# A change to a kernel

A Trainium2 kernel in raw Bass. Each change is traced through the code before it is run; then its result is given, and at the end why.

## The inputs

The reference program's inputs, by name, type and shape:

~~~text
x: float32 [4, 256, 128]
ctx_512: float32 [4, 256, 64]
L0_attn_in_w_cls: float32 [384, 128]
L0_attn_in_b_cls: float32 [384]
L0_attn_out_w_cls: float32 [128, 128]
L0_attn_out_b_cls: float32 [128]
L0_attn_in_w_loc: float32 [384, 128]
L0_attn_in_b_loc: float32 [384]
L0_attn_out_w_loc: float32 [128, 128]
L0_attn_out_b_loc: float32 [128]
L0_xattn_Wk: float32 [128, 128]
L0_xattn_bk: float32 [128]
L0_xattn_Wq: float32 [128, 128]
L0_xattn_bq: float32 [128]
L0_xattn_Wv: float32 [128, 128]
L0_xattn_bv: float32 [128]
L0_xattn_Wck: float32 [64, 128]
L0_xattn_bck: float32 [128]
L0_xattn_Wcq: float32 [128, 128]
L0_xattn_bcq: float32 [128]
L0_xattn_Wcv: float32 [64, 128]
L0_xattn_bcv: float32 [128]
L0_xattn_Wp: float32 [128, 128]
L0_xattn_bp: float32 [128]
L0_ffn_norm_weight: float32 [128]
L0_ffn_router_weight: float32 [16, 128]
L0_ffn_router_bias: float32 [16]
L0_ffn_fc1_weight: float32 [16, 512, 128]
L0_ffn_fc1_bias: float32 [16, 512]
L0_ffn_fc2_weight: float32 [16, 128, 512]
L0_ffn_fc2_bias: float32 [16, 128]
L1_attn_w_ln_z: float32 [128, 128]
L1_attn_b_ln_z: float32 [128]
L1_attn_w_dt: float32 [128, 128]
L1_attn_b_dt: float32 [128]
L1_attn_w_y: float32 [128, 128]
L1_attn_b_y: float32 [128]
L1_attn_w_yact: float32 [128, 128]
L1_attn_b_yact: float32 [128]
L1_attn_h0: float32 [128]
L1_attn_w_fc: float32 [512, 128]
L1_attn_b_fc: float32 [512]
L1_attn_w_fcact: float32 [512, 128]
L1_attn_b_fcact: float32 [512]
L1_attn_w_out: float32 [128, 512]
L1_attn_b_out: float32 [128]
L1_attn_g_sio: float32 [128]
L1_attn_g_ffn: float32 [128]
L1_xattn_Wq: float32 [128, 128]
L1_xattn_bq: float32 [128]
L1_xattn_Wk: float32 [64, 128]
L1_xattn_bk: float32 [128]
L1_xattn_Wv: float32 [64, 128]
L1_xattn_bv: float32 [128]
L1_xattn_Wo: float32 [128, 128]
L1_xattn_bo: float32 [128]
L1_ffn_Wr: float32 [128, 8]
L1_ffn_W1: float32 [8, 128, 192]
L1_ffn_W2: float32 [8, 192, 128]
L1_ffn_W3: float32 [8, 128, 192]
~~~

## The kernel

This version passes the check below. Parts that the changes do not touch are left out, as marked.

~~~python
import concourse.bass as bass
from concourse import mybir
from contextlib import ExitStack
F32 = mybir.dt.float32
BF16 = mybir.dt.bfloat16
U32 = mybir.dt.uint32
ALU = mybir.AluOpType
ACT = mybir.ActivationFunctionType
AX = mybir.AxisListType
BATCH, SEQ, D = 4, 256, 128
CTX_D = 64
HEADS, HD = 16, 8
WIN = 16
P = 128
TILES = BATCH * SEQ // P
TOK = BATCH * SEQ
QT = SEQ // P
E0, F0 = 16, 512
CAP = TOK // E0
PAIRS = E0 // 2
FT = F0 // P
E1, F1 = 8, 192
HT = E1 * F1 // P
# ... lines 24 to 27 left out
LN_EPS, MOE_EPS, RMS_EPS = 1e-5, 1e-5, 1e-6
# ... lines 29 to 55 left out
def memory(nc, ctx):
# ... lines 57 to 61 left out
    def sb(name, shape, dt=F32):
        return ctx.enter_context(nc.sbuf_tensor(name, shape, dt))
    m.sb = sb
# ... lines 65 to 78 left out
    m.arena = sb("arena", [P, 20480])
    a = m.arena
    bf = lambda lo, n: a[:, lo:lo + n].bitcast(BF16)
# ... lines 82 to 86 left out
    m.ident = sb("ident", [P, P])
    m.identb = sb("identb", [P, P], BF16)
# ... lines 89 to 92 left out
    m.eps = sb("eps", [P, 4])
# ... lines 94 to 101 left out
    m.hid = sb("hid", [P, 2, 512])
# ... lines 103 to 106 left out
    m.stats = sb("stats", [P, TILES, 6])
    m.mv = sb("mv", [P, TILES, 2])
    m.rstd = sb("rstd", [P, TILES])
    m.veps = sb("veps", [P, TILES])
# ... lines 111 to 122 left out
def chain(engine, sem):
    count = [0]
    def link(ins):
        count[0] += 1
        ins.then_inc(sem, 1)
        engine.wait_ge(sem, count[0])
    return link
def prelude(nc, m, dram):
    with ExitStack() as ctx:
        m.pre_sems = []
        def sem(n):
            m.pre_sems.append(nc.alloc_semaphore("pre_" + n))
            return m.pre_sems[-1]
        sb = lambda n, s, d=F32: ctx.enter_context(nc.sbuf_tensor("pre_" + n, s, d))
        in_w, in_x, in_c, in_fc, in_res = sem("in_w"), sem("in_x"), sem("in_c"), sem("in_fc"), sem("in_res")
        fc_in = m.fc_loaded
        const, dchain, achain = sem("const"), sem("dchain"), sem("achain")
        s_k, s_ke, s_v, s_ve, s_q, s_qe, s_sc, s_nm, s_ex, s_pn = [sem(n) for n in (
            "k", "ke", "v", "ve", "q", "qe", "sc", "nm", "ex", "pn")]
        s_pt, s_pte, s_cx, s_cxe, s_o = [sem(n) for n in ("pt", "pte", "cx", "cxe", "o")]
        scaled = sem("scaled")
# ... lines 144 to 156 left out
        B = m.bank
# ... lines 158 to 173 left out
        def _(pool):
# ... lines 175 to 181 left out
            def select(t, keep, fill, base, cm, pattern):
                step(g.affine_select(out=t, in_=t, compare_op=keep, fill=fill, base=base,
                                     pattern=pattern, channel_multiplier=cm))
# ... lines 185 to 215 left out
        def _(pe):
# ... lines 217 to 222 left out
            t.matmul(B[4][:, 0:BATCH], w128(m, "cls_q"), m.xT[0][:, 0:TOK:SEQ], start=True, stop=True).then_inc(s_q, 1)
# ... lines 224 to 232 left out
            for i in range(TILES):
                t.transpose(B[7][:, i * HEADS:(i + 1) * HEADS], pc[:, i // 2, (i % 2) * P:(i % 2 + 1) * P],
                            m.ident[0:HEADS, 0:HEADS]).then_inc(s_pt, 1)
# ... lines 236 to 246 left out
        def _(act):
# ... lines 248 to 262 left out
            s.copy(rd[:, :], den[:, :]).then_inc(s_ex, 1)
        @block.vector
        def _(dve):
# ... lines 266 to 269 left out
            v.tensor_tensor(qblk[:, :, :], hmask[:, :].unsqueeze(1).broadcast_to([P, BATCH, HEADS]),
                            q4[:, :].unsqueeze(2).broadcast_to([P, BATCH, HEADS]), ALU.mult).then_inc(s_qe, 1)
            dve.wait_ge(in_c, 32)
            for c in range(2):
                dve.wait_ge(s_v, 4 * c + 4)
                v.tensor_tensor(vc[:, 4 * c:4 * c + 4, :], B[2 + c][:, :].rearrange("p (t e) -> p t e", e=D),
                                row(m, "cls_v").unsqueeze(1).broadcast_to([P, 4, D]), ALU.add).then_inc(s_ve, 1)
# ... lines 277 to 284 left out
            v.tensor_tensor(pc[:, :, :], pc[:, :, :], negm[:, :].unsqueeze(2).broadcast_to([HEADS, BATCH, SEQ]),
                            ALU.mult).then_inc(s_pn, 1)
# ... lines 287 to 291 left out
            v.tensor_reduce(cc[:, :], cx[:, :, :], AX.X, ALU.add).then_inc(s_cxe, 1)
# ... lines 293 to 311 left out
def attention_pipeline(nc, m, jobs, tag, max_banks):
# ... lines 313 to 315 left out
    B = m.bank
# ... lines 317 to 330 left out
    with ExitStack() as ctx:
        sem = lambda n: m.ctx.enter_context(nc.semaphore(tag + n))
        m0_full, m0_read, m1_full, m1_read = sem("m0_full"), sem("m0_read"), sem("m1_full"), sem("m1_read")
        stack = [sem(f"stack{i}") for i in range(3)]
        shift = [sem(f"shift{i}") for i in range(3)]
        high_in, split, v_in = sem("high_in"), sem("split"), sem("v_in")
        max_mm, max_read, scores, exps, pv_done = sem("max_mm"), sem("max_read"), sem("scores"), sem("exps"), sem("pv_done")
        nm_split, nm_rem, nmT_in = sem("nm_split"), sem("nm_rem"), sem("nmT_in")
        ot_in, y_ready, yT_in, x1_ready, x1T_in = sem("ot_in"), sem("y_ready"), sem("yT_in"), sem("x1_ready"), sem("x1T_in")
        dchain, res_ready, var_ready, rstd_ready, veps_ready = sem("dchain"), sem("res_ready"), sem("var_ready"), sem("rstd_ready"), sem("veps_ready")
        cleared, ones_in = sem("cleared"), sem("ones_in")
# ... lines 342 to 355 left out
        def _(sp):
            for n, j in enumerate(jobs):
# ... lines 358 to 366 left out
                parts = m.qkl[n % 2]
                terms = [(0, 0), (0, 1), (0, 2), (1, 0), (1, 1), (2, 0)]
                for part in range(3):
                    if part:
                        sp.wait_ge(split, 3 * n + (1 if part == 1 else 3))
                    for term, (ql, kl) in enumerate(terms):
                        rows = slice(HD * term, HD * term + HD)
                        if ql == part:
                            sp.dma_start(q[rows, :, :], parts[:, part, 0:SEQ]).then_inc(stack[buf], 16)
                        if kl == part:
                            sp.dma_start(k[rows, :, :], parts[:, part, SEQ:2 * SEQ]).then_inc(stack[buf], 16)
# ... lines 378 to 382 left out
        def _(pool):
            g = nc.gpsimd
            g.memset(m.arena[32:64, 6144:12288], 0.0).then_inc(cleared, 1)
            g.memset(m.arena[64:68, 6144:12288], BF16_ONES).then_inc(cleared, 1)
            pool.wait_ge(cleared, 4)
            for slot in range(slots):
                n = at(slot, S_SPLIT)
                if n is not None:
                    j = jobs[n]
                    pool.wait_ge(high_in, n + 1)
                    src, parts = m.qk32[n % 2], m.qkl[n % 2]
                    g.tensor_tensor(parts[:, 1, :], src[:, :], parts[:, 0, :], ALU.subtract).then_inc(split, 1)
                    pool.wait_ge(split, 3 * n + 1)
                    g.tensor_tensor(m.rem[:, :], src[:, :], parts[:, 0, :], ALU.subtract).then_inc(split, 1)
                    pool.wait_ge(split, 3 * n + 2)
                    g.tensor_tensor(parts[:, 2, :], m.rem[:, :], parts[:, 1, :], ALU.subtract).then_inc(split, 1)
                    pool.wait_ge(split, 3 * n + 3)
                    if j.out:
# ... lines 401 to 403 left out
                        g.tensor_tensor(m.xres[:, t, :], j.out["x"][:, t, :],
                                        row(m, j.out["bias"]).unsqueeze(1).broadcast_to([P, QT, D]),
                                        ALU.add).then_inc(res_ready, 1)
                        pool.wait_ge(res_ready, out_no[n] + 1)
                n = at(slot, S_SHIFT - 2)
                if n is not None:
# ... lines 410 to 412 left out
                    x, parts = m.nmax[n % 2], m.nml[n % 2]
                    g.tensor_copy(parts[:, :, 0:HEADS], x[:, :, :]).then_inc(nm_split, 1)
                    pool.wait_ge(nm_split, 2 * n + 1)
                    g.tensor_tensor(parts[:, :, HEADS:2 * HEADS], x[:, :, :], parts[:, :, 0:HEADS],
                                    ALU.subtract).then_inc(nm_split, 1)
                    pool.wait_ge(nm_split, 2 * n + 2)
                n = at(slot, S_OUT + 2)
                if n is not None and jobs[n].out:
                    i = out_no[n]
                    pool.wait_ge(var_ready, i + 1)
                    g.tensor_scalar(m.veps[:, 0:QT], m.mv[:, 0:QT, 1], LN_EPS, None, ALU.add).then_inc(veps_ready, 1)
                    pool.wait_ge(veps_ready, i + 1)
                    g.tensor_tensor(m.rstd[:, 0:QT], m.veps[:, 0:QT], m.eps[:, 0:1].broadcast_to([P, QT]),
                                    ALU.pow).then_inc(rstd_ready, 1)
                    pool.wait_ge(rstd_ready, i + 1)
        @block.tensor
        def _(pe):
            t = nc.tensor
            for slot in range(slots):
# ... lines 432 to 463 left out
                if n is not None:
# ... lines 465 to 468 left out
                    for k in range(QT):
                        lo = j.b * SEQ + k * P
# ... lines 471 to 480 left out
                if n is not None:
# ... lines 482 to 484 left out
                    for q in range(QT):
                        for g in range(2):
                            c = 2 * q + g
                            ins = t.transpose(M0[:, c * P:(c + 1) * P], m.ot[:, g, q * P:(q + 1) * P], m.ident[:, :])
                    ins.then_inc(m0_full, 1)
                n = at(slot, S_YT)
                if n is not None and jobs[n].out:
# ... lines 492 to 494 left out
                    for q in range(QT):
                        ins = t.transpose(M0[:, q * P:(q + 1) * P], m.y[n % 2][:, q, :], m.ident[:, :])
                    ins.then_inc(m0_full, 1)
                n, r = inside(slot, S_MAX)
                if n is not None and r < len(jobs[n].units):
# ... lines 500 to 518 left out
                    if j.kind == CAUSAL:
                        ins = t.matmul(out[:, :, w - P:w], m.identb[:, :], m.causal_qk[:, 0:nh, :],
                                       start=False, stop=True, skip_group_check=True)
                    if j.kind == LOCAL:
                        ins = t.matmul(out, m.identb[:, :], m.local_qk[:, qt, :, :],
# ... lines 524 to 526 left out
                if n is not None:
# ... lines 528 to 535 left out
                    for k, (q0, q1) in enumerate(QSPAN[j.kind]):
# ... lines 537 to 540 left out
                    if j.kind == CAUSAL:
                        ins = t.matmul(bank[:, :].rearrange("p (k c) -> p k c", k=2)[:, :, 0:P], m.identb[:, :],
                                       m.causal_kq[:, :, :], start=False, stop=True, skip_group_check=True)
                    if j.kind == LOCAL:
                        ins = t.matmul(bank[:, 0:o].rearrange("p (k c) -> p k c", k=2), m.identb[:, :],
# ... lines 546 to 548 left out
                if n is not None and r % 4 == 0:
# ... lines 550 to 557 left out
                    for k, (q0, q1) in enumerate(QSPAN[j.kind]):
                        cuts = [q0, q1] if k == 0 or g % 2 or j.kind != LOCAL else [q0, QSPAN[j.kind][0][1], q1]
                        o0 = sum(b - a for a, b in QSPAN[j.kind][:k])
                        for a, b in zip(cuts, cuts[1:]):
                            for i in range(4):
                                h = 4 * g + i
                                lo = (g // 2) * SEQ
                                ins = t.matmul(PV[n % len(PV)][32 * i:32 * i + 32, lo + a:lo + b],
# ... lines 566 to 570 left out
        def _(act):
            s = nc.scalar
            for slot in range(slots):
                n = at(slot, S_QKE)
                if n is not None:
                    j = jobs[n]
                    act.wait_ge(m0_full, m0_no["qk", n] + 1)
                    if n >= 2:
                        act.wait_ge(split, 3 * (n - 1))
# ... lines 580 to 585 left out
                    s.copy(m.qkl[n % 2][:, 0, :], m.qk32[n % 2][:, :]).then_inc(high_in, 1)
                n = at(slot, S_SHIFT + 1)
                if n is not None:
# ... lines 589 to 591 left out
                    s.copy(m.nmT[n % 2][:, :], M1[0:2 * HEADS, 0:P].bitcast(BF16)).then_inc(m1_read, 1)
                    act.wait_ge(m1_read, m1_no["shift", n] + 1)
                    s.sem_inc(nmT_in, 1)
                n = at(slot, S_YT + 1)
                if n is not None and jobs[n].out:
# ... lines 597 to 600 left out
                    s.copy(m.yT[:, :], M0[:, 0:SEQ]).then_inc(m0_read, 1)
                    act.wait_ge(m0_read, m0_no["yt", n] + 1)
                    s.sem_inc(yT_in, 1)
                n = at(slot, S_X1T + 1)
                if n is not None and n in x1ts:
                    act.wait_ge(m0_full, m0_no["x1t", n] + 1)
                    b = jobs[n].b
                    s.copy(jobs[n].out["xT"][:, b * SEQ:(b + 1) * SEQ], M0[:, 0:SEQ]).then_inc(m0_read, 1)
                    act.wait_ge(m0_read, m0_no["x1t", n] + 1)
                    s.sem_inc(x1T_in, 1)
                n = at(slot, S_EV)
                if n is not None:
# ... lines 613 to 615 left out
                    s.copy(m.ot[:, :, :], PV[n % len(PV)][:, :].rearrange("p (g q) -> p g q", g=2)).then_inc(ot_in, 1)
# ... lines 617 to 625 left out
        def _(dve):
            v = nc.vector
            link = chain(dve, dchain)
            v.memset(m.arena[32:64, 0:6144], 0.0).then_inc(cleared, 1)
            v.memset(m.arena[64:66, 0:6144], 0.0).then_inc(cleared, 1)
            link(v.memset(m.arena[:, 16384:20480], 0.0))
# ... lines 632 to 637 left out
            for slot in range(slots):
                n = at(slot, S_VE)
                if n is not None:
# ... lines 641 to 644 left out
                    for k in range(QT):
                        for u in range(2):
                            heads = m.vaug[n % 4][:, k].rearrange("p (g u j) c -> p g u j c", g=2, u=2)
                            split = lambda x: x.rearrange("p (g u j d) -> p g u j d", g=2, u=2, d=HD)[:, :, u]
                            ins = v.tensor_tensor(heads[:, :, u, :, 16 * u:16 * u + HD], split(M1[:, k * D:(k + 1) * D]),
                                                  split(j.vrow), ALU.add)
                    ins.then_inc(m1_read, 1)
                    dve.wait_ge(m1_read, m1_no["v", n] + 1)
                    v.sem_inc(v_in, 1)
                n = at(slot, S_OTT + 1)
                if n is not None:
# ... lines 656 to 663 left out
                    for u in range(2):
                        ins = v.tensor_tensor(yv[:, :, u], ot[:, :, u, :, 0:HD],
                                              rd[:, :, u].unsqueeze(3).broadcast_to([P, 4, 4, HD]), ALU.mult)
                    ins.then_inc(m0_read, 1)
                    dve.wait_ge(m0_read, m0_no["ott", n] + 1)
                    if j.adds:
                        link(v.tensor_tensor(m.y[n % 2][:, :, :], m.y[n % 2][:, :, :], m.y[(n - 1) % 2][:, :, :], ALU.add))
                    v.sem_inc(y_ready, 1)
                n = at(slot, S_OUT + 1)
                if n is not None and jobs[n].out:
# ... lines 674 to 677 left out
                    ts = slice(QT * j.b, QT * j.b + QT)
                    v.tensor_tensor(m.z[:, :, :], M1[:, 0:SEQ].rearrange("p (q d) -> p q d", q=QT),
                                    m.xres[:, ts, :], ALU.add).then_inc(m1_read, 1)
# ... lines 681 to 683 left out
                    for q in range(QT):
                        link(v.bn_stats(m.stats[:, q, :], m.z[:, q, :]))
                    for q in range(QT):
                        ins = v.bn_aggr(m.mv[:, q, :], m.stats[:, q, :])
                    ins.then_inc(var_ready, 1)
                n = at(slot, S_OUT + 3)
                if n is not None and jobs[n].out:
                    j = jobs[n]
                    dve.wait_ge(rstd_ready, out_no[n] + 1)
                    dve.wait_ge(var_ready, out_no[n] + 1)
                    for q in range(QT):
                        ins = v.tensor_scalar(j.out["y"][:, QT * j.b + q, :], m.z[:, q, :], m.mv[:, q, 0:1],
                                              m.rstd[:, q:q + 1], ALU.subtract, ALU.mult)
# ... lines 697 to 735 left out
def expert_choice(nc, m, dram):
    with ExitStack() as ctx:
        sem = lambda n: m.ctx.enter_context(nc.semaphore("moe_" + n))
        sb = lambda n, s, d=F32: ctx.enter_context(nc.sbuf_tensor("moe_" + n, s, d))
        B = m.bank
        a = m.arena
        bf = lambda lo, n: a[:, lo:lo + n].bitcast(BF16)
        onehot = bf(0, 4096).rearrange("p (t s) -> p t s", t=TILES)
        onehotT = bf(4096, 4096).rearrange("p (r t) -> p r t", r=PAIRS)
        fc2 = a[:, 8192:16384].rearrange("p (e f d) -> p e f d", e=E0, f=FT)
        xn = a[:, 16384:17408].rearrange("p (t d) -> p t d", t=TILES)
        xnl = bf(17408, 1536).rearrange("p (l t d) -> p l t d", l=3, t=TILES)
# ... lines 748 to 752 left out
        ones = sb("ones", [E0, TOK], BF16)
        posb = sb("posb", [E0, TOK], BF16)
# ... lines 755 to 760 left out
        pick = sb("pick", [P, TILES, E0])
# ... lines 762 to 770 left out
        wr = sb("wr", [P, E0])
# ... lines 772 to 774 left out
        hid = [m.hid[:, i, :].rearrange("p (a b c) -> p a b c", a=2, c=CAP) for i in range(2)]
        hact = [m.qk32[i][:, :].rearrange("p (a b c) -> p a b c", a=2, c=CAP) for i in range(2)]
        yg = m.xT[1][:, :].rearrange("p (r d) -> p r d", d=D)
        ygl = bf(17408, 1536).rearrange("p (l r d) -> p l r d", l=3, r=PAIRS)
        w_in, fc2_in, const, dchain, achain, pchain = sem("w_in"), sem("fc2_in"), sem("const"), sem("dchain"), sem("achain"), sem("pchain")
        ms_ready, rs_ready, xn_ready, xnT_mm, xnT_in, lg_mm, lg_in = [sem(n) for n in (
            "ms_ready", "rs_ready", "xn_ready", "xnT_mm", "xnT_in", "lg_mm", "lg_in")]
        lgT_mm, lgT_in, pos_ready, posT_mm, posT_in, bc_mm, bc_read = [sem(n) for n in (
            "lgT_mm", "lgT_in", "pos_ready", "posT_mm", "posT_in", "bc_mm", "bc_read")]
        e_ready, xnl_ready, oh_ready, xe_mm, xe_in, gl_ready, gs_mm, gs_in = [sem(n) for n in (
            "e_ready", "xnl_ready", "oh_ready", "xe_mm", "xe_in", "gl_ready", "gs_mm", "gs_in")]
        h_mm, h_in, h_act, y_mm, y_in, ygl_ready, out_mm, fin = [sem(n) for n in (
            "h_mm", "h_in", "h_act", "y_mm", "y_in", "ygl_ready", "out_mm", "fin")]
        var_ready, rstd_ready, ex_in = sem("var_ready"), sem("rstd_ready"), sem("ex_in")
# ... lines 789 to 791 left out
        def _(sp):
            sp.dma_start(wr[:, :], dram["routerT"]).then_inc(w_in, 16)
            sp.dma_start(rb[:, :], dram["router_b"]).then_inc(w_in, 16)
            sp.dma_start(b1[:, :, :], dram["fc1b"]).then_inc(w_in, 16)
            for half in range(2):
                src = dram["fc2b"].rearrange("(r o) d -> o r d", o=2)[half:half + 1, :, :]
                sp.dma_start(b2[64 * half:64 * half + 64, :, :], src.to_broadcast([64, PAIRS, D])).then_inc(w_in, 16)
            sp.dma_start(fc2, dram["fc2T"]).then_inc(fc2_in, 16)
            sp.wait_ge(w_in, 80)
            sp.wait_ge(fc2_in, 16)
        @block.gpsimd
        def _(pool):
            g = nc.gpsimd
            link = chain(pool, pchain)
            link(g.iota(iota_i[:, :], pattern=[[1, CAP]], base=0, channel_multiplier=0))
            link(g.iota(pmod_i[:, :], pattern=[[0, 1]], base=0, channel_multiplier=1))
# ... lines 808 to 810 left out
            link(g.tensor_scalar(pm64[:, :], pmod[:, :], float(CAP), -float(CAP), ALU.is_ge, ALU.mult))
            g.tensor_tensor(pmod[:, :], pmod[:, :], pm64[:, :], ALU.add).then_inc(const, 1)
            pool.wait_ge(const, 2)
            link(g.memset(esel[:, :, :, :], 0.0))
            g.affine_select(out=esel[:, :, :, :], in_=esel[:, :, :, :], compare_op=ALU.not_equal, fill=1.0, base=0,
                            pattern=[[-2, PAIRS], [-1, 2], [0, CAP]], channel_multiplier=1).then_inc(const, 1)
# ... lines 817 to 820 left out
            g.tensor_tensor(m.rstd[:, :], m.veps[:, :], m.eps[:, 0:1].broadcast_to([P, TILES]), ALU.pow).then_inc(rs_ready, 1)
# ... lines 822 to 824 left out
            link(g.tensor_tensor(m.x[1][:, :, :], xn, xnl[:, 0], ALU.subtract))
            link(g.tensor_copy(xnl[:, 1], m.x[1][:, :, :]))
            g.tensor_tensor(xnl[:, 2], m.x[1][:, :, :], xnl[:, 1], ALU.subtract).then_inc(xnl_ready, 1)
            pool.wait_ge(xnl_ready, 1)
            pool.wait_ge(var_ready, 1)
            g.tensor_tensor(m.rstd[:, :], m.veps[:, :], m.eps[:, 0:1].broadcast_to([P, TILES]), ALU.pow).then_inc(rstd_ready, 1)
        @block.tensor
        def _(pe):
            t = nc.tensor
            pe.wait_ge(xn_ready, 1)
            for i in range(TILES):
                t.transpose(B[i // 4][:, (i % 4) * P:(i % 4 + 1) * P], xn[:, i, :], m.ident[:, :]).then_inc(xnT_mm, 1)
            pe.wait_ge(w_in, 80)
            for c in range(2):
                pe.wait_ge(xnT_in, c + 1)
                t.matmul(B[2 + c][0:E0, :], wr[:, :], xnT[:, 512 * c:512 * c + 512], start=True, stop=True).then_inc(lg_mm, 1)
            pe.wait_ge(lg_in, 2)
            for i in range(TILES):
                t.transpose(B[4][:, i * E0:(i + 1) * E0], logits[:, i * P:(i + 1) * P], m.ident[0:E0, 0:E0]).then_inc(lgT_mm, 1)
            pe.wait_ge(pos_ready, 1)
            for i in range(TILES):
                t.transpose(B[5][:, i * E0:(i + 1) * E0], pos[:, i * P:(i + 1) * P], m.ident[0:E0, 0:E0]).then_inc(posT_mm, 1)
# ... lines 847 to 874 left out
            def second(r):
# ... lines 876 to 881 left out
                ins.then_inc(y_mm, 1)
# ... lines 883 to 901 left out
            pe.wait_ge(gs_in, 1)
# ... lines 903 to 910 left out
        def _(act):
            s = nc.scalar
            for c in range(2):
                act.wait_ge(xnT_mm, 4 * c + 4)
                s.copy(xnT[:, 512 * c:512 * c + 512], B[c][:, :]).then_inc(xnT_in, 1)
            act.wait_ge(w_in, 80)
            for c in range(2):
                act.wait_ge(lg_mm, c + 1)
# ... lines 919 to 921 left out
            for c in range(2):
                act.wait_ge(xe_mm, 1)
                s.copy(xeT[:, 512 * c:512 * c + 512], B[c][:, :]).then_inc(xe_in, 1)
            for r in range(PAIRS):
                act.wait_ge(h_in, r + 1)
                if r >= 2:
                    act.wait_ge(y_mm, r - 1)
                s.activation(hact[r % 2][:, :, :, :], hid[r % 2][:, :, :, :], ACT.Gelu).then_inc(h_act, 1)
        @block.vector
        def _(dve):
            v = nc.vector
            link = chain(dve, dchain)
            link(v.tensor_tensor(m.x[1][:, :, :], x2[:, :, :], x2[:, :, :], ALU.mult))
            link(v.tensor_reduce(m.veps[:, :], m.x[1][:, :, :], AX.X, ALU.add))
            v.tensor_scalar(m.veps[:, :], m.veps[:, :], 1.0 / D, MOE_EPS, ALU.mult, ALU.add).then_inc(ms_ready, 1)
            dve.wait_ge(rs_ready, 1)
            link(v.tensor_tensor(xn, x2[:, :, :], m.rstd[:, :].unsqueeze(2).broadcast_to([P, TILES, D]), ALU.mult))
            v.tensor_tensor(xn, xn, row(m, "moe_norm").unsqueeze(1).broadcast_to([P, TILES, D]), ALU.mult).then_inc(xn_ready, 1)
# ... lines 940 to 943 left out
            v.tensor_tensor(lgT[:, :, :], lt, red[:, :].unsqueeze(2).broadcast_to([P, TILES, E0]), ALU.subtract).then_inc(lgT_in, 1)
# ... lines 945 to 950 left out
            link(v.tensor_tensor_scan(pos[:, :], ones[:, :], work[:, :], 0.0, ALU.mult, ALU.add))
            link(v.tensor_tensor(pos[:, :], pos[:, :], work[:, :], ALU.mult))
            v.tensor_scalar(pos[:, :], pos[:, :], -1.0, None, ALU.add).then_inc(pos_ready, 1)
# ... lines 954 to 958 left out
            for i in range(TILES):
                v.tensor_tensor(onehot[:, i, :].rearrange("p (e s) -> p e s", e=E0),
                                iota_s[:, :].unsqueeze(1).broadcast_to([P, E0, CAP]),
                                posT[:, i, :].unsqueeze(2).broadcast_to([P, E0, CAP]), ALU.is_equal).then_inc(oh_ready, 1)
            dve.wait_ge(ex_in, 1)
            link(v.tensor_reduce(red[:, :], gate[:, :, :], AX.X, ALU.add))
            link(v.reciprocal(inv[:, :], red[:, :]))
            link(v.tensor_tensor(gate[:, :, :], gate[:, :, :], inv[:, :].unsqueeze(2).broadcast_to([P, TILES, E0]), ALU.mult))
            link(v.tensor_scalar(pick[:, :, :], posT[:, :, :], 0.0, None, ALU.is_ge))
            link(v.tensor_tensor(gate[:, :, :], gate[:, :, :], pick[:, :, :], ALU.mult))
            link(v.tensor_reduce(red[:, :], gate[:, :, :], AX.X, ALU.add))
            link(v.tensor_scalar(inv[:, :], red[:, :], 0.0, None, ALU.is_equal))
            link(v.tensor_tensor(red[:, :], red[:, :], inv[:, :], ALU.add))
            link(v.reciprocal(inv[:, :], red[:, :]))
            link(v.tensor_tensor(gate[:, :, :], gate[:, :, :], inv[:, :].unsqueeze(2).broadcast_to([P, TILES, E0]), ALU.mult))
            link(v.tensor_copy(gl[:, :, 0, :], gate[:, :, :]))
            link(v.tensor_tensor(grem[:, :, :], gate[:, :, :], gl[:, :, 0, :], ALU.subtract))
            link(v.tensor_copy(gl[:, :, 1, :], grem[:, :, :]))
            v.tensor_tensor(gl[:, :, 2, :], grem[:, :, :], gl[:, :, 1, :], ALU.subtract).then_inc(gl_ready, 1)
            dve.wait_ge(gs_mm, 1)
            for r in range(PAIRS):
                for half in range(2):
                    e = 2 * r + half
                    part = B[6][64 * half:64 * half + 64, r * 3 * E0:(r + 1) * 3 * E0].rearrange("p (l e) -> p l e", l=3)
                    ins = v.tensor_reduce(gslot[64 * half:64 * half + 64, r:r + 1], part[:, :, e], AX.X, ALU.add)
            ins.then_inc(gs_in, 1)
            def bias_in(r):
# ... lines 986 to 988 left out
                v.tensor_tensor(hid[r % 2][:, :, :, :].rearrange("p o f c -> p (o f) c"),
                                B[r % 2][:, :].rearrange("p (g c) -> p g c", c=CAP),
                                b1[:, 2 * r:2 * r + 2, :].rearrange("p o f -> p (o f)").unsqueeze(2).broadcast_to([P, 2 * FT, CAP]),
                                ALU.add).then_inc(h_in, 1)
# ... lines 993 to 1000 left out
            dve.wait_ge(gs_in, 1)
            dve.wait_ge(w_in, 80)
            for c in range(2):
                dve.wait_ge(y_mm, 4 * c + 4)
                part = yg[:, 4 * c:4 * c + 4, :]
                link(v.tensor_tensor(part, B[4 + c][:, :].rearrange("p (r d) -> p r d", d=D), b2[:, 4 * c:4 * c + 4, :], ALU.add))
                link(v.tensor_tensor(part, part, gslot[:, 4 * c:4 * c + 4].unsqueeze(2).broadcast_to([P, 4, D]), ALU.mult))
            rem = m.x[1][:, :, :]
            link(v.tensor_copy(ygl[:, 0], yg[:, :, :]))
            link(v.tensor_tensor(rem, yg[:, :, :], ygl[:, 0], ALU.subtract))
            link(v.tensor_copy(ygl[:, 1], rem))
            v.tensor_tensor(ygl[:, 2], rem, ygl[:, 1], ALU.subtract).then_inc(ygl_ready, 1)
            norm_tiles(nc, m, dve, link, x2, lambda c: B[6 + c][:, :], x3, out_mm,
                       var_ready, rstd_ready)
def norm_tiles(nc, m, dve, link, x, part, y, part_ready, var_ready, rstd_ready):
    v = nc.vector
    for i in range(TILES):
        if i % 4 == 0:
            dve.wait_ge(part_ready, i + 4)
            link(v.tensor_tensor(x[:, i:i + 4, :], x[:, i:i + 4, :],
                                 part(i // 4).rearrange("p (t d) -> p t d", d=D), ALU.add))
        link(v.bn_stats(m.stats[:, i, :], x[:, i, :]))
        link(v.bn_aggr(m.mv[:, i, :], m.stats[:, i, :]))
    v.tensor_scalar(m.veps[:, :], m.mv[:, :, 1], LN_EPS, None, ALU.add).then_inc(var_ready, 1)
    dve.wait_ge(rstd_ready, 1)
    for i in range(TILES):
        link(v.tensor_scalar(y[:, i, :], x[:, i, :], m.mv[:, i, 0:1], m.rstd[:, i:i + 1], ALU.subtract, ALU.mult))
def recurrence(nc, m, dram):
    with ExitStack() as ctx:
        sem = lambda n: m.ctx.enter_context(nc.semaphore("rec_" + n))
        sb = lambda n, s, d=F32: ctx.enter_context(nc.sbuf_tensor("rec_" + n, s, d))
        B = m.bank
        a = m.arena
# ... lines 1034 to 1037 left out
        hid = a[:, 8192:12288].rearrange("p (f t) -> p f t", f=FT)
        sil = [a[:, 12288 + 512 * i:12800 + 512 * i] for i in range(2)]
        ndt = sb("ndt", [P, 1])
        dchain = sem("dchain")
        ms_ready, rs_ready, xn_ready, tr_mm, tr_in = [sem(n) for n in ("ms_ready", "rs_ready", "xn_ready", "tr_mm", "tr_in")]
        p_mm, p_in, neg, gates, h_ready, y_mm, y_in, yt_mm = [sem(n) for n in (
            "p_mm", "p_in", "neg", "gates", "h_ready", "y_mm", "y_in", "yt_mm")]
        ffn_mm, s_in, hid_in, out_mm, var_ready, rstd_ready, zf = [sem(n) for n in (
            "ffn_mm", "s_in", "hid_in", "out_mm", "var_ready", "rstd_ready", "zf")]
        xt_mm = sem("xt_mm")
        xt_in = sem("xt_in")
# ... lines 1049 to 1053 left out
        def _(pool):
            for i in range(2):
                pool.wait_ge(ms_ready, i + 1)
                nc.gpsimd.tensor_tensor(m.rstd[:, :], m.veps[:, :], m.eps[:, 0:1].broadcast_to([P, TILES]), ALU.pow).then_inc(rs_ready, 1)
                pool.wait_ge(rs_ready, i + 1)
            pool.wait_ge(var_ready, 1)
            nc.gpsimd.tensor_tensor(m.rstd[:, :], m.veps[:, :], m.eps[:, 0:1].broadcast_to([P, TILES]), ALU.pow).then_inc(rstd_ready, 1)
        @block.tensor
        def _(pe):
            t = nc.tensor
            def transposed(k):
                pe.wait_ge(xn_ready, k + 1)
                for i in range(TILES):
                    t.transpose(B[i // 4][:, (i % 4) * P:(i % 4 + 1) * P], xn[:, i, :], m.ident[:, :]).then_inc(tr_mm, 1)
# ... lines 1068 to 1070 left out
            for k, name in enumerate(("lnz", "dt", "yact")):
# ... lines 1072 to 1074 left out
            for c in range(2):
                pe.wait_ge(h_ready, 2 * c + 2)
                t.matmul(B[c][:, :], w128(m, "wy"), h[:, 512 * c:512 * c + 512], start=True, stop=True).then_inc(y_mm, 1)
            pe.wait_ge(gates, 1)
            for c in range(2):
                pe.wait_ge(y_in, c + 1)
                for i in range(4 * c, 4 * c + 4):
                    t.transpose(B[2 + i // 4][:, (i % 4) * P:(i % 4 + 1) * P], yT[:, i * P:(i + 1) * P], m.ident[:, :]).then_inc(yt_mm, 1)
            transposed(1)
            pe.wait_ge(tr_in, 4)
            for u in range(2 * FT):
                f, c = divmod(u, 2)
                if u >= 3:
                    pe.wait_ge(hid_in, u - 2)
# ... lines 1089 to 1092 left out
            pe.wait_ge(hid_in, 2 * FT)
            for i in range(TILES):
                for f in range(FT):
                    ins = t.matmul(B[i // 4][:, (i % 4) * D:(i % 4 + 1) * D], hid[:, f, i * P:(i + 1) * P],
# ... lines 1097 to 1099 left out
            for i in range(TILES):
                t.transpose(B[2 + i // 4][:, (i % 4) * P:(i % 4 + 1) * P], m.x[1][:, i, :], m.ident[:, :]).then_inc(xt_mm, 1)
        @block.scalar
        def _(act):
# ... lines 1104 to 1109 left out
            for c in range(2):
                hf = slice(512 * c, 512 * c + 512)
# ... lines 1112 to 1115 left out
            for c in range(2):
                act.wait_ge(p_mm, 5 + c)
                s.activation(sg[:, 512 * c:512 * c + 512], B[6 + c][:, :], ACT.Silu, bias=col(m, "yact")).then_inc(gates, 1)
# ... lines 1119 to 1122 left out
            for u in range(2 * FT):
                f, c = divmod(u, 2)
                act.wait_ge(ffn_mm, u + 1)
                if u >= 2:
                    act.wait_ge(hid_in, u - 1)
                s.activation(sil[u % 2], B[3 + 2 * (u % 3)][:, :], ACT.Silu, bias=col(m, f"act{f}")).then_inc(s_in, 1)
            for c in range(2):
                act.wait_ge(xt_mm, 4 * c + 4)
                s.copy(m.xT[1][:, 512 * c:512 * c + 512], B[2 + c][:, :]).then_inc(xt_in, 1)
        @block.vector
        def _(dve):
            v = nc.vector
            link = chain(dve, dchain)
            def rms(x, k):
                link(v.tensor_tensor(sq, x[:, :, :], x[:, :, :], ALU.mult))
                link(v.tensor_reduce(m.veps[:, :], sq, AX.X, ALU.add))
                v.tensor_scalar(m.veps[:, :], m.veps[:, :], 1.0 / D, RMS_EPS, ALU.mult, ALU.add).then_inc(ms_ready, 1)
                dve.wait_ge(rs_ready, k + 1)
                v.tensor_tensor(xn[:, :, :], x[:, :, :], m.rstd[:, :].unsqueeze(2).broadcast_to([P, TILES, D]), ALU.mult).then_inc(xn_ready, 1)
            rms(x3, 0)
            for c in range(2):
                dve.wait_ge(p_in, c + 1)
                hf = slice(512 * c, 512 * c + 512)
                link(v.tensor_tensor(fg[:, hf], fg[:, hf], zg[:, hf], ALU.mult))
                for b in range(2 * c, 2 * c + 2):
                    sl = slice(b * SEQ, (b + 1) * SEQ)
                    v.tensor_tensor_scan(h[:, sl], og[:, sl], fg[:, sl], col(m, "h0"), ALU.mult, ALU.add).then_inc(h_ready, 1)
            dve.wait_ge(gates, 2)
            for c in range(2):
                hf = slice(512 * c, 512 * c + 512)
                dve.wait_ge(y_mm, c + 1)
                v.scalar_tensor_tensor(out=yT[:, hf], in0=B[c][:, :], scalar=col(m, "wy"), in1=sg[:, hf],
                                       op0=ALU.add, op1=ALU.mult).then_inc(y_in, 1)
            for c in range(2):
                dve.wait_ge(yt_mm, 4 * c + 4)
                link(v.tensor_tensor(xr[:, 4 * c:4 * c + 4, :], B[2 + c][:, :].rearrange("p (t d) -> p t d", d=D),
                                     x3[:, 4 * c:4 * c + 4, :], ALU.add))
            rms(xr, 1)
            link(v.tensor_tensor(xr[:, :, :], xr[:, :, :], x3[:, :, :], ALU.add))
            link(v.tensor_tensor(xr[:, :, :], xr[:, :, :], row(m, "mlp_out").unsqueeze(1).broadcast_to([P, TILES, D]), ALU.add))
            for u in range(2 * FT):
                f, c = divmod(u, 2)
                dve.wait_ge(s_in, u + 1)
                v.scalar_tensor_tensor(out=hid[:, f, 512 * c:512 * c + 512], in0=B[2 + 2 * (u % 3)][:, :],
                                       scalar=col(m, f"fc{f}"), in1=sil[u % 2], op0=ALU.add, op1=ALU.mult).then_inc(hid_in, 1)
            norm_tiles(nc, m, dve, link, xr, lambda c: B[c][:, :], m.x[1], out_mm,
                       var_ready, rstd_ready)
            v.sem_inc(zf, 1)
def top2_mixture(nc, m, out):
    with ExitStack() as ctx:
        sem = lambda n: m.ctx.enter_context(nc.semaphore("top_" + n))
        sb = lambda n, s, d=F32: ctx.enter_context(nc.sbuf_tensor("top_" + n, s, d))
        B = m.bank
        w1, w3 = m.fcw[:, 0:HT * P], m.fcw[:, HT * P:2 * HT * P]
# ... lines 1177 to 1184 stand in the diff
        idxf = sb("idxf", [P, TILES, 2])
        iota_i = sb("iota_i", [P, E1], mybir.dt.int32)
        iota_e = sb("iota_e", [P, E1])
        w = sb("w", [P, TILES, 2])
# ... lines 1189 to 1258 stand in the diff
            link(v.tensor_copy(idxf[:, :, :], idx[:, :, 0:2]))
            v.tensor_tensor(w[:, :, :], top[:, :, 0:2], top[:, :, 0:1].broadcast_to([P, TILES, 2]), ALU.subtract).then_inc(dif, 1)
            dve.wait_ge(ex, 1)
            link(v.tensor_reduce(den[:, :], w[:, :, :], AX.X, ALU.add))
            link(v.reciprocal(den[:, :], den[:, :]))
            link(v.tensor_tensor(w[:, :, :], w[:, :, :], den[:, :].unsqueeze(2).broadcast_to([P, TILES, 2]), ALU.mult))
            dve.wait_ge(iot, 2)
            for k, c in enumerate((comb, comb2)):
                link(v.tensor_tensor(c[:, :, :], iota_e[:, :].unsqueeze(1).broadcast_to([P, TILES, E1]),
# ... lines 1268 to 1295 stand in the diff
        prelude(nc, m, dram)
        nc.clear_and_free_semaphores(m.pre_sems)
        nc.all_engine_barrier()
        layer0_attention(nc, m)
        expert_choice(nc, m, dram)
        recurrence(nc, m, dram)
        layer1_cross(nc, m)
        top2_mixture(nc, m, {"wr": dram["last_r"], "y": out})
def kernel(**inputs):
    import numpy as np
    import concourse.bacc as bacc
    from concourse.bass_utils import run_bass_kernel_spmd as run
    a = {k: np.asarray(v) for k, v in inputs.items()}
    con = np.ascontiguousarray
    def heads_last(w):
        return w.reshape(w.shape[:-1] + (HEADS, HD)).swapaxes(-1, -2).reshape(w.shape)
    def thirds(name):
        return [a[name][i * D:(i + 1) * D] for i in range(3)]
    cw, cb, lw, lb = thirds("L0_attn_in_w_cls"), thirds("L0_attn_in_b_cls"), thirds("L0_attn_in_w_loc"), thirds("L0_attn_in_b_loc")
    mats = {"cls_q": cw[0].T, "cls_k": cw[1].T, "cls_v": cw[2].T, "cls_o": a["L0_attn_out_w_cls"].T,
            "loc_q": heads_last(lw[0].T), "loc_k": heads_last(lw[1].T), "loc_v": lw[2].T, "loc_o": a["L0_attn_out_w_loc"].T,
            "self_q": heads_last(a["L0_xattn_Wq"]), "self_k": heads_last(a["L0_xattn_Wk"]), "self_v": a["L0_xattn_Wv"],
            "cross_q": heads_last(a["L0_xattn_Wcq"]), "self_o": a["L0_xattn_Wp"],
            "lnz": a["L1_attn_w_ln_z"].T, "dt": a["L1_attn_w_dt"].T, "wy": a["L1_attn_w_y"].T, "yact": a["L1_attn_w_yact"].T,
            "enc_q": heads_last(a["L1_xattn_Wq"]), "enc_o": a["L1_xattn_Wo"]}
    mats64 = {"cross_k": heads_last(a["L0_xattn_Wck"]), "cross_v": a["L0_xattn_Wcv"],
              "enc_k": heads_last(a["L1_xattn_Wk"]), "enc_v": a["L1_xattn_Wv"]}
    cols = {"loc_q": heads_last(lb[0]), "loc_k": heads_last(lb[1]), "self_q": heads_last(a["L0_xattn_bq"]),
            "self_k": heads_last(a["L0_xattn_bk"]), "cross_q": heads_last(a["L0_xattn_bcq"]),
            "cross_k": heads_last(a["L0_xattn_bck"]), "enc_q": heads_last(a["L1_xattn_bq"]), "enc_k": heads_last(a["L1_xattn_bk"]),
            "cls_q": cb[0], "cls_k": cb[1], "lnz": a["L1_attn_b_ln_z"], "dt": a["L1_attn_b_dt"], "wy": a["L1_attn_b_y"],
            "yact": a["L1_attn_b_yact"], "h0": a["L1_attn_h0"], "g_sio": a["L1_attn_g_sio"], "g_ffn": a["L1_attn_g_ffn"]}
    for i in range(FT):
        cols[f"fc{i}"] = a["L1_attn_b_fc"][i * P:(i + 1) * P]
        cols[f"act{i}"] = a["L1_attn_b_fcact"][i * P:(i + 1) * P]
    rows = {"loc_v": lb[2], "loc_o": a["L0_attn_out_b_loc"], "cls_v": cb[2], "cls_o": a["L0_attn_out_b_cls"],
            "self_v": a["L0_xattn_bv"], "cross_v": a["L0_xattn_bcv"], "self_o": a["L0_xattn_bp"],
            "moe_norm": a["L0_ffn_norm_weight"], "mlp_out": a["L1_attn_b_out"], "enc_v": a["L1_xattn_bv"], "enc_o": a["L1_xattn_bo"]}
    w1 = a["L1_ffn_W1"].transpose(1, 0, 2).reshape(D, E1 * F1)
    w3 = a["L1_ffn_W3"].transpose(1, 0, 2).reshape(D, E1 * F1)
    w2 = a["L1_ffn_W2"].reshape(HT, P, D).transpose(1, 0, 2).reshape(P, HT * D)
    arrays = {
        "x": a["x"],
        "xT": a["x"].reshape(TOK, D).T,
        "ctxT": a["ctx_512"].reshape(TOK, CTX_D).T,
        "w128": np.stack([mats[n] for n in W128], axis=1),
        "w64": np.stack([mats64[n] for n in W64], axis=1),
        "cols": np.stack([cols[n] for n in COLS], axis=1),
# ... lines 1344 to 1353 left out
        "last": np.concatenate([w1, w3, w2], axis=1),
# ... lines 1355 to 1363 left out
~~~

## The check

Each version is built for the chip and then run in the instruction-level simulator with its race detector on. The run must end, and the outputs must be finite and agree with the reference within bounds. A version can fail by a data race, a semaphore race, a deadlock, NaN or inf, wrong values, a read of memory that it has not written, or a refusal by the build. The simulator fills memory that was never written with NaN and refuses most reads of bytes that still belong to an earlier tile.

## Change 1, to the kernel above

~~~diff
--- before.py
+++ after.py
@@ -1177,8 +1177,14 @@
         w2 = m.fcw[:, 2 * HT * P:3 * HT * P].rearrange("p (f d) -> p f d", d=D)
         wr = sb("wr", [P, E1])
         x5, x5T = m.x[2], m.xT[0]
-        hid = m.arena[:, 0:HT * TOK].rearrange("p (f t) -> p f t", f=HT)
-        sil = [m.arena[:, 12288 + 512 * i:12800 + 512 * i] for i in range(3)]
+        a = m.arena
+        bf = lambda lo, n: a[:, lo:lo + n].bitcast(BF16)
+        hid = [a[:, 512 * i:512 * (i + 1)] for i in range(2)]
+        sil = [a[:, 1024 + 512 * i:1536 + 512 * i] for i in range(2)]
+        outT = a[:, 2048:3072]
+        pick_e = bf(3072, HT * P // 2).rearrange("p (e h) -> p e h", e=E1)
+        pick = bf(3072, HT * P // 2)
+        combT = bf(4096, TOK // 2)
         lg = sb("lg", [P, TILES, E1])
         top = sb("top", [P, TILES, 8])
         idx = sb("idx", [P, TILES, 8], U32)
@@ -1189,70 +1195,120 @@
         den = sb("den", [P, TILES])
         comb = sb("comb", [P, TILES, E1])
         comb2 = sb("comb2", [P, TILES, E1])
-        w_in, iot, dchain, lg_mm, ex, dif, hg_mm, s_in, hid_in, y_mm, y_read = [sem(n) for n in (
-            "w_in", "iot", "dchain", "lg_mm", "ex", "dif", "hg_mm", "s_in", "hid_in", "y_mm", "y_read")]
+        crem = sb("crem", [P, TILES, E1])
+        cpart = sb("cpart", [P, TILES, 3, E1], BF16)
+        w_in, iot, dchain, lg_mm, ex, dif, hg_mm, s_in, gs_in, hid_in = [sem(n) for n in (
+            "w_in", "iot", "dchain", "lg_mm", "ex", "dif", "hg_mm", "s_in", "gs_in", "hid_in")]
+        picks, split, cT_mm, cT_in, cb_mm, o_mm, oT_in, ot_mm = [sem(n) for n in (
+            "picks", "split", "cT_mm", "cT_in", "cb_mm", "o_mm", "oT_in", "ot_mm")]
         var_ready, rstd_ready, stored, done = sem("var_ready"), sem("rstd_ready"), sem("stored"), sem("done")
         block = ctx.enter_context(nc.Block())
+        NU = 2 * HT
+        ACC = (B[6], B[7])
         @block.sync
         def _(sp):
             sp.dma_start(wr[:, :], out["wr"]).then_inc(w_in, 16)
-            sp.wait_ge(done, 1)
-            sp.dma_start(out["y"].rearrange("b (t p) e -> p (b t) e", p=P), m.x[1][:, :, :]).then_inc(stored, 16)
-            sp.wait_ge(stored, 16)
+            y = out["y"].rearrange("b (t p) e -> p (b t) e", p=P)
+            for c in range(2):
+                sp.wait_ge(done, 4 * c + 4)
+                sp.dma_start(y[:, 4 * c:4 * c + 4, :], m.x[1][:, 4 * c:4 * c + 4, :]).then_inc(stored, 16)
+            sp.wait_ge(stored, 32)
         @block.gpsimd
         def _(pool):
             g = nc.gpsimd
             g.iota(iota_i[:, :], pattern=[[1, E1]], base=0, channel_multiplier=0).then_inc(iot, 1)
             pool.wait_ge(iot, 1)
             g.tensor_copy(iota_e[:, :], iota_i[:, :]).then_inc(iot, 1)
-            pool.wait_ge(iot, 2)
-            pool.wait_ge(var_ready, 1)
-            g.tensor_tensor(m.rstd[:, :], m.veps[:, :], m.eps[:, 0:1].broadcast_to([P, TILES]), ALU.pow).then_inc(rstd_ready, 1)
+            g.memset(a[:, 3072:3072 + HT * P // 2], 0.0).then_inc(picks, 1)
+            for l in range(3):
+                pool.wait_ge(picks, 1 + l)
+                g.affine_select(out=pick_e, in_=pick_e, compare_op=ALU.not_equal, fill=1.0, base=-E1 * l,
+                                pattern=[[-1, E1], [0, F1]], channel_multiplier=1).then_inc(picks, 1)
+            pool.wait_ge(picks, 4)
+            for c in range(2):
+                pool.wait_ge(var_ready, c + 1)
+                g.tensor_tensor(m.rstd[:, 4 * c:4 * c + 4], m.veps[:, 4 * c:4 * c + 4], m.eps[:, 0:1].broadcast_to([P, 4]),
+                                ALU.pow).then_inc(rstd_ready, 1)
+                pool.wait_ge(rstd_ready, c + 1)
         @block.tensor
         def _(pe):
             t = nc.tensor
             keep_warm(nc, m, B[7], 3 * WARM // 2)
             pe.wait_ge(w_in, 16)
             for i in range(TILES):
-                t.matmul(B[7][:, i * E1:(i + 1) * E1], x5T[:, i * P:(i + 1) * P], wr[:, :], start=True, stop=True).then_inc(lg_mm, 1)
+                t.matmul(B[6][:, i * E1:(i + 1) * E1], x5T[:, i * P:(i + 1) * P], wr[:, :], start=True, stop=True).then_inc(lg_mm, 1)
             pe.wait_ge(m.last_loaded, 16)
-            for u in range(2 * HT):
+            def hidden(u):
                 c, f = divmod(u, HT)
-                if u >= 3:
-                    pe.wait_ge(hid_in, u - 2)
-                k = 2 * (u % 3)
+                k = 3 * (u % 2)
+                if u >= 2:
+                    pe.wait_ge(gs_in, u - 1)
                 t.matmul(B[k][:, :], w1[:, f * P:(f + 1) * P], x5T[:, 512 * c:512 * c + 512], start=True, stop=True)
                 t.matmul(B[k + 1][:, :], w3[:, f * P:(f + 1) * P], x5T[:, 512 * c:512 * c + 512],
                          start=True, stop=True).then_inc(hg_mm, 1)
-            pe.wait_ge(hid_in, 2 * HT)
+            def weigh(u):
+                c, f = divmod(u, HT)
+                if u >= 2:
+                    pe.wait_ge(hid_in, u - 1)
+                t.matmul(B[3 * (u % 2) + 2][:, :], pick[0:3 * E1, f * P:(f + 1) * P], combT[0:3 * E1, 512 * c:512 * c + 512],
+                         start=True, stop=True).then_inc(cb_mm, 1)
+            def project(u):
+                c, f = divmod(u, HT)
+                pe.wait_ge(hid_in, u + 1)
+                t.matmul(ACC[c][:, :], w2[:, f, :], hid[u % 2], start=(f == 0), stop=(f == HT - 1)).then_inc(o_mm, 1)
+            def untranspose(c):
+                pe.wait_ge(oT_in, c + 1)
+                for i in range(4):
+                    ins = t.transpose(ACC[c][:, i * P:(i + 1) * P], outT[:, 512 * c + i * P:512 * c + (i + 1) * P], m.ident[:, :])
+                ins.then_inc(ot_mm, 1)
+            hidden(0)
+            hidden(1)
+            pe.wait_ge(split, 1)
             for i in range(TILES):
-                for q in range(2):
-                    u = 2 * i + q
-                    if u >= 6:
-                        pe.wait_ge(y_read, u - 5)
-                    for e in range(q, E1, 2):
-                        lo, dst = e * F1, B[u % 6][:, (e // 2) * D:(e // 2 + 1) * D]
-                        parts = [(lo // P, lo % P, P if lo % P == 0 else 64), (lo // P + 1, 0, 64 if lo % P == 0 else P)]
-                        for k, (f, p0, n) in enumerate(parts):
-                            ins = t.matmul(dst, hid[p0:p0 + n, f, i * P:(i + 1) * P], w2[p0:p0 + n, f, :],
-                                           start=(k == 0), stop=(k == 1))
-                    ins.then_inc(y_mm, 1)
+                ins = t.transpose(B[7][0:3 * E1, i * P // 2:(i + 1) * P // 2].bitcast(BF16),
+                                  cpart[:, i].rearrange("p l e -> p (l e)"), m.identb[:, :])
+            ins.then_inc(cT_mm, 1)
+            pe.wait_ge(picks, 4)
+            pe.wait_ge(cT_in, 1)
+            weigh(0)
+            weigh(1)
+            for u in range(2, NU):
+                hidden(u)
+                weigh(u)
+                project(u - 2)
+                if u == HT + 3:
+                    untranspose(0)
+            project(NU - 2)
+            project(NU - 1)
+            untranspose(1)
         @block.scalar
         def _(act):
             s = nc.scalar
             act.wait_ge(dif, 1)
             s.activation(w[:, :, :], w[:, :, :], ACT.Exp).then_inc(ex, 1)
-            for u in range(2 * HT):
+            def silu(u):
                 act.wait_ge(hg_mm, u + 1)
-                if u >= 3:
-                    act.wait_ge(hid_in, u - 2)
-                s.activation(sil[u % 3], B[2 * (u % 3)][:, :], ACT.Silu).then_inc(s_in, 1)
+                if u >= 2:
+                    act.wait_ge(hid_in, u - 1)
+                s.activation(sil[u % 2], B[3 * (u % 2)][:, :], ACT.Silu).then_inc(s_in, 1)
+            def out_copy(c):
+                act.wait_ge(o_mm, HT * (c + 1))
+                s.copy(outT[:, 512 * c:512 * c + 512], ACC[c][:, :]).then_inc(oT_in, 1)
+            silu(0)
+            silu(1)
+            act.wait_ge(cT_mm, 1)
+            s.copy(combT[0:3 * E1, :], B[7][0:3 * E1, :].bitcast(BF16)).then_inc(cT_in, 1)
+            for u in range(2, NU):
+                silu(u)
+                if u == HT + 2:
+                    out_copy(0)
+            out_copy(1)
         @block.vector
         def _(dve):
             v = nc.vector
             link = chain(dve, dchain)
             dve.wait_ge(lg_mm, 8)
-            link(v.tensor_copy(lg[:, :, :], B[7][:, 0:TILES * E1].rearrange("p (t e) -> p t e", e=E1)))
+            link(v.tensor_copy(lg[:, :, :], B[6][:, 0:TILES * E1].rearrange("p (t e) -> p t e", e=E1)))
             for i in range(TILES):
                 link(v.max(top[:, i, :], lg[:, i, :]))
                 link(v.max_index(idx[:, i, :], top[:, i, :], lg[:, i, :]))
@@ -1268,28 +1324,40 @@
                                      idxf[:, :, k:k + 1].broadcast_to([P, TILES, E1]), ALU.is_equal))
                 link(v.tensor_tensor(c[:, :, :], c[:, :, :], w[:, :, k:k + 1].broadcast_to([P, TILES, E1]), ALU.mult))
             link(v.tensor_tensor(comb[:, :, :], comb[:, :, :], comb2[:, :, :], ALU.add))
-            for u in range(2 * HT):
-                c, f = divmod(u, HT)
+            link(v.tensor_copy(cpart[:, :, 0, :], comb[:, :, :]))
+            link(v.tensor_tensor(crem[:, :, :], comb[:, :, :], cpart[:, :, 0, :], ALU.subtract))
+            link(v.tensor_copy(cpart[:, :, 1, :], crem[:, :, :]))
+            v.tensor_tensor(cpart[:, :, 2, :], crem[:, :, :], cpart[:, :, 1, :], ALU.subtract).then_inc(split, 1)
+            def gated(u):
+                k = 3 * (u % 2)
                 dve.wait_ge(s_in, u + 1)
-                v.tensor_tensor(hid[:, f, 512 * c:512 * c + 512], B[2 * (u % 3) + 1][:, :], sil[u % 3], ALU.mult).then_inc(hid_in, 1)
-            for i in range(TILES):
-                for q in range(2):
-                    u = 2 * i + q
-                    dve.wait_ge(y_mm, u + 1)
-                    for e in range(q, E1, 2):
-                        ins = v.scalar_tensor_tensor(out=x5[:, i, :], in0=B[u % 6][:, (e // 2) * D:(e // 2 + 1) * D],
-                                                     scalar=comb[:, i, e:e + 1], in1=x5[:, i, :], op0=ALU.mult, op1=ALU.add)
-                        if e < E1 - 2:
-                            link(ins)
-                    ins.then_inc(y_read, 1)
-                    dve.wait_ge(y_read, u + 1)
-                link(v.bn_stats(m.stats[:, i, :], x5[:, i, :]))
-                link(v.bn_aggr(m.mv[:, i, :], m.stats[:, i, :]))
-            v.tensor_scalar(m.veps[:, :], m.mv[:, :, 1], LN_EPS, None, ALU.add).then_inc(var_ready, 1)
-            dve.wait_ge(rstd_ready, 1)
-            for i in range(TILES):
-                link(v.tensor_scalar(m.x[1][:, i, :], x5[:, i, :], m.mv[:, i, 0:1], m.rstd[:, i:i + 1], ALU.subtract, ALU.mult))
-            v.sem_inc(done, 1)
+                v.tensor_tensor(sil[u % 2], B[k + 1][:, :], sil[u % 2], ALU.mult).then_inc(gs_in, 1)
+                dve.wait_ge(gs_in, u + 1)
+                dve.wait_ge(cb_mm, u + 1)
+                if u >= 2:
+                    dve.wait_ge(o_mm, u - 1)
+                v.tensor_tensor(hid[u % 2], B[k + 2][:, :], sil[u % 2], ALU.mult).then_inc(hid_in, 1)
+            def norm_half(c):
+                dve.wait_ge(ot_mm, c + 1)
+                ts = slice(4 * c, 4 * c + 4)
+                link(v.tensor_tensor(x5[:, ts, :], x5[:, ts, :], ACC[c][:, :].rearrange("p (t d) -> p t d", d=D), ALU.add))
+                for i in range(4 * c, 4 * c + 4):
+                    link(v.bn_stats(m.stats[:, i, :], x5[:, i, :]))
+                    link(v.bn_aggr(m.mv[:, i, :], m.stats[:, i, :]))
+                v.tensor_scalar(m.veps[:, ts], m.mv[:, ts, 1], LN_EPS, None, ALU.add).then_inc(var_ready, 1)
+            def norm_out(c):
+                dve.wait_ge(rstd_ready, c + 1)
+                for i in range(4 * c, 4 * c + 4):
+                    v.tensor_scalar(m.x[1][:, i, :], x5[:, i, :], m.mv[:, i, 0:1], m.rstd[:, i:i + 1],
+                                    ALU.subtract, ALU.mult).then_inc(done, 1)
+            for u in range(NU):
+                gated(u)
+                if u == HT + 4:
+                    norm_half(0)
+                if u == HT + 6:
+                    norm_out(0)
+            norm_half(1)
+            norm_out(1)
 def build(nc, dram, out):
     with ExitStack() as ctx:
         m = memory(nc, ctx)
~~~

### Trace

1. Hunks in order.
- Views: `hid` becomes two 512-column buffers at arena 0:1024, `sil` two at 1024:2048, `outT` 2048:3072, `pick` bf16 from 3072, `combT` bf16 from 4096.
- Names: `crem`, `cpart`, eighteen semaphores in two lists in place of eleven, `NU`, `ACC = (B[6], B[7])`.
- Sync: two output DMAs, on `done` 4 and 8.
- Pool: memset and three selects on `pick`, and rstd in halves.
- PE: logits move to B[6]; new `hidden`, `weigh`, `project`, `untranspose`; combine transposes into B[7].
- Scalar: silu on two slots, copies to `combT` and `outT`.
- Vector: bf16 split of `comb`, `gated`, `norm_half`, `norm_out`.

2. Arena layout. HT = 8*192/128 = 12. `HT * P // 2` = 768 words, so `pick` covers 3072:3840, which is 1536 bf16, and `pick_e` is 8 x 192. `combT` covers 4096:4608, 1024 bf16. Apart from `pick` and `pick_e`, which are the same words, no two views overlap. `crem` adds 256 bytes a partition and `cpart` 384; the total cannot be formed from the printed lines.

3. Does the Pool memset at 3072 run into the previous layer's use of the arena? It waits only on its own iota. How a block closes is not printed. The printed `expert_choice` issues `sp.dma_start(fc2, ...)` into arena 8192:16384 with no wait although the attention before it uses that arena, and `attention_pipeline` opens with unguarded arena memsets. The unchanged code therefore already needs the block boundary to order engines, and the memset asks nothing more of it.

4. Contents of `pick`. The select value is p - e - 8l; `not_equal` keeps the input, and fill 1.0 lands where p = 8l + e. For l = 0, 1, 2 that gives rows 0..23. The waits `picks >= 1 + l` put each select behind the previous writer, and PE waits `picks >= 4`. Column e*192 + h is the flat hidden index in which `w1` is laid out on the host. PE reads only rows 0:24.

5. Contents of `combT`. `cpart[:, i]` flattened is [128, 24] bf16; each transpose writes 24 partitions by 128 bf16 at words 64i:64i+64, and eight fill bank 7 (512 words). Output and input are both bf16, with even unit-step runs on word boundaries, the form the Trainium skill's PSUM page says lands each element at its own address. Row l*8 + e matches `pick`. The Scalar copy reads exactly partitions 0:24, all written. The three `cpart` parts are linked, the last raising `split`; the transposes wait for `split` 1.

6. Can PE reuse B[6] or B[7] too early? B[6] holds logits, copied by Vector with `link` before anything else there. Its next writer, `project(0)`, waits `hid_in` 1, raised by Vector after that copy. B[7] holds combine transposes, read by Scalar before `cT_in`; PE waits `cT_in` 1 before `weigh(0)`, so `project(12)`, its next writer, comes later. `keep_warm` also uses B[7], on PE's own queue; its body is left out.

7. Slots, first trips. `hidden(0)` and `hidden(1)` fill B[0], B[1] and B[3], B[4]; `weigh` uses B[2] and B[5]. At u = 2, `hidden(2)` waits `gs_in` 1: `gated(0)` has read B[1], and since it first waited `s_in` 1, silu has read B[0]. `weigh(2)` waits `hid_in` 1, so B[2] has been read. `silu(2)` waits `hid_in` 1, after the last read of `sil[0]`. `gated(2)` waits `o_mm` 1, so `project(0)` has read `hid[0]`. Each of the four reuses has its wait.

8. In `gated`, the first multiply writes `sil` in place and the second reads it. `dve.wait_ge(gs_in, u + 1)` stands between them, as the Vector page requires for a same-engine read after write. Each multiply has one PSUM and one SBUF input.

9. Do the queues cycle at startup? PE issues two hiddens, then waits `split`. Vector reaches `split` after `ex`, and Scalar issues the Exp first. Scalar then does silu 0 and 1 and waits `cT_mm`. PE transposes, Scalar copies, PE weighs 0 and 1, and Vector's `gated(0)` and `gated(1)` have `cb_mm` 1 and 2. At trip u, `weigh(u)` needs `gated(u-2)`, which needs `weigh(u-2)` and `project(u-4)`; both sit in trip u-2. Nothing points forward.

10. Middle handover. `project(11)` is in trip 13, so `o_mm` reaches 12. Scalar runs `out_copy(0)` after `silu(14)`, which needs `hg_mm` 15 from trip 14. PE meets `untranspose(0)` in trip 15 and waits `oT_in` 1, already obtainable. Vector runs `norm_half(0)` after `gated(16)` and waits `ot_mm` 1; PE has passed trip 15 by then. `norm_out(0)` after `gated(18)` needs only Pool's rstd. Chain intact.

11. Tail. `project(22)` and `project(23)` wait `hid_in` 23 and 24; `gated(23)` needs `o_mm` 22, from `project(21)` in trip 23. `out_copy(1)` waits `o_mm` 24, `untranspose(1)` waits `oT_in` 2, and `norm_half(1)` waits `ot_mm` 2.

12. Accumulation. B[6] has start at u = 0 and stop at 11, B[7] start at 12 and stop at 23. Between them PE writes only other banks, and the Trainium skill's PSUM page confines a first matmul's clearing to its own bank. The transposes overwrite a bank only after Scalar copied it.

13. Values. `ACC[c]` is w2-tile transposed times hid, [d, 512 tokens]; transposing 128-token pieces gives [token, d], and `(t d)` matches the x5 add. Weighting the hidden row before W2 equals weighting the expert output. Three bf16 parts recover the fp32 gate nearly in full, against 1.0 weights in fp32 PSUM. `m.last_loaded` guards w1, w3 and w2.

14. Norm and store. `veps`, `rstd` and `mv` halves are disjoint; `var_ready` and `rstd_ready` carry 1 then 2, each from one engine. Four `done` increments per half come from Vector's FIFO queue, and Sync waits 4 and 8. Both DMAs share `stored`, but the only wait is 32, their full total, so no partial count is trusted.

15. Removed waits. `pool.wait_ge(iot, 2)` goes, yet Pool never reads `iota_e` and Vector waits `iot` 2 itself. `y_mm` and `y_read` go with their block. Seven more persistent semaphores bring the printed persistent counts to about 150 with two attention pipelines.

16. Weighing. No fault was found in order, slots, values or operands. The riskiest access is the reuse of B[7] for gate transposes and later as accumulator; `pe.wait_ge(cT_in, 1)` closes it. What remains is unseen: `keep_warm`, space and the block boundary. The forecast is that the run ends and agrees with the reference.

Verdict before the run: it passes the check (chance of passing: 87 in 100).

### Result

The version passed the check. It also gave the right result on a Trainium2 chip.

## Why change 1 passed

A near version failed with a data race:

~~~text
RaceCondition: Single-core race (core 0)
WRITE(arena) without proper synchronization with prior op WRITE(arena) which is Pool instruction #172, but this WRITE is only synchronized with Pool instructions through #170.
Prior Instruction I-7207 :  PL Memset out=[dt.float32@arena_set+4096:[[20480, 128], [1, 512]]] mode=Const constant=0  update:S[top_picks]++1
Current Instruction I-7445 : ACT TensorCopy wait:S[top_cT_mm]>=1 out=[dt.bfloat16@arena_set+8192:[[40960, 24], [1, 1024]]] in=[dt.bfloat16@bank7_set:[[1024, 24], [1, 1024]]]  update:S[top_cT_in]++1
~~~

From that version to this one:

~~~diff
--- before.py
+++ after.py
@@ -1221,10 +1221,9 @@
             g.tensor_copy(iota_e[:, :], iota_i[:, :]).then_inc(iot, 1)
             g.memset(a[:, 3072:3072 + HT * P // 2], 0.0).then_inc(picks, 1)
-            g.memset(a[:, 4096:4096 + TOK // 2], 0.0).then_inc(picks, 1)
             for l in range(3):
-                pool.wait_ge(picks, 2 + l)
+                pool.wait_ge(picks, 1 + l)
                 g.affine_select(out=pick_e, in_=pick_e, compare_op=ALU.not_equal, fill=1.0, base=-E1 * l,
                                 pattern=[[-1, E1], [0, F1]], channel_multiplier=1).then_inc(picks, 1)
-            pool.wait_ge(picks, 5)
+            pool.wait_ge(picks, 4)
             for c in range(2):
                 pool.wait_ge(var_ready, c + 1)
@@ -1252,5 +1251,5 @@
                 if u >= 2:
                     pe.wait_ge(hid_in, u - 1)
-                t.matmul(B[3 * (u % 2) + 2][:, :], pick[:, f * P:(f + 1) * P], combT[:, 512 * c:512 * c + 512],
+                t.matmul(B[3 * (u % 2) + 2][:, :], pick[0:3 * E1, f * P:(f + 1) * P], combT[0:3 * E1, 512 * c:512 * c + 512],
                          start=True, stop=True).then_inc(cb_mm, 1)
             def project(u):
@@ -1270,5 +1269,5 @@
                                   cpart[:, i].rearrange("p l e -> p (l e)"), m.identb[:, :])
             ins.then_inc(cT_mm, 1)
-            pe.wait_ge(picks, 5)
+            pe.wait_ge(picks, 4)
             pe.wait_ge(cT_in, 1)
             weigh(0)
~~~

The place that could most easily break is `combT`. Its only printed writer is Scalar's `s.copy(combT[0:3 * E1, :], ...)`, which fills 24 partitions, and `weigh` reads exactly those through `combT[0:3 * E1, ...]`. No zeroing of the other rows is needed.

The near version read all 128 partitions, so Pool cleared `combT` with `g.memset(a[:, 4096:4096 + TOK // 2], 0.0)`. The message names the pair: I-7207, that memset at arena+4096 over 512 words, and I-7445, the copy into bf16 offset 8192 (the same word, 4096) on 24 partitions. The copy waits only for `cT_mm`. PE raises `cT_mm` before its own `pe.wait_ge(picks, 5)`, so that wait orders PE's later reads but passes nothing to Scalar. Pool is known to Scalar only through #170, likely the `iota_e` copy reached by way of `iot`, Vector and `split`; the memset is #172.

The rule comes from the message and the Trainium skill: engines run independently, so two writes to the same bytes need a semaphore path between them. The clear could land after the copy and erase the gates; that version on a chip: not run. Here the second writer is gone, and `pick`, still cleared and selected on Pool, reaches PE behind `pe.wait_ge(picks, 4)`.

The trace in hindsight. The forecast was right. Steps 4 and 5 decided it: rows 0:24 of `pick` and `combT` are the only ones PE reads, and all are written. Neither says that a full-height read of `combT` would need a second writer, and step 16 ranked the reuse of B[7] as riskiest instead; `pe.wait_ge(cT_in, 1)` does close that one.

The counts hold on recount: 12 hidden tiles, 768 words of `pick`, 512 words in bank 7, trips 13 to 18, 18 semaphores for 11, and about 150 in all. 

Step 3 rested on an unprinted block boundary, step 6 on the unprinted body of `keep_warm`, step 15 on an assumed two attention pipelines, and step 2 left space open. The pass in the simulator and on the chip settles these doubts for this version.

To carry over. When a change adds a clear of a buffer on one engine and a fill on another, check that the filling engine itself has a semaphore path from the clear; if the clear is dropped, check that every reader is limited to the filled partitions.
